# Cross-attention output of batch 0 added to every batch of x

A Trainium2 kernel in raw Bass, and a series of changes to it. Each change is traced through the code, then its result is given.

The kernel projects queries, keys and values of batch 0 in fp32r high and low parts, evacuating each PSUM bank with the Scalar engine, the Vector engine or both, then walks four blocks of 128 query rows with 16 heads each. Per head, PE forms scores three heads ahead, the Vector engine takes the negated maximum, the Scalar engine exponentiates with row sums, PE transposes the probabilities, and every four heads `weigh_values` sums one group of `att_t`. `turn_back` transposes the groups into `att_ps`, `normalize` divides by the row sums into both `att` and `att_ps`, and the Vector engine and Pool add the result to eight groups of four batches held in SBUF slots. Row block 0 is finished in two column halves, so there are five units in all. Counting semaphores order everything between engines, and the sync engine loads, stores and reloads the slots by those counts.

## The reference

~~~python
import numpy as np
import jax
import jax.numpy as jnp
def _softmax(x, axis=-1):
    return jax.nn.softmax(x, axis=axis)
def _gelu(x):
    return jax.nn.gelu(x, approximate=True)
def _silu(x):
    return jax.nn.silu(x)
def _sigmoid(x):
    return jax.nn.sigmoid(x)
def _layernorm(x, axis=-1, eps=1e-05):
    m = jnp.mean(x, axis=axis, keepdims=True)
    v = jnp.var(x, axis=axis, keepdims=True)
    return (x - m) / jnp.sqrt(v + eps)
def _scatter_add(tgt, idx, src, axis=0):
    return tgt.at[idx].add(src)
def _segment_sum(src, seg, n):
    return jax.ops.segment_sum(src, seg, n)
kernel_name = 'mk_xattn_seq_d1_seqx_r2_4e2fd5'
def setup_inputs(seed: int=0):
    np.random.seed(seed)
    _w = jnp.asarray
    def _rec_inputs():
        import jax
        import jax.numpy as jnp
        _rk = jax.random.key(seed)
        x = 7.22e-05 + 1 * jax.random.normal(jax.random.fold_in(_rk, 1), (32, 512, 512), jnp.float32)
        _lenS = 512 - jax.random.randint(jax.random.fold_in(_rk, 7), (32,), 0, max(1, 512 // 4) + 1, jnp.int32)
        _lenS2 = 512 - jax.random.randint(jax.random.fold_in(_rk, 8), (32,), 0, max(1, 512 // 4) + 1, jnp.int32)
        _ctx_1024P = jax.random.normal(jax.random.fold_in(_rk, 11), (32, 16, 512), jnp.float32)
        _ctx_1024c = jax.random.dirichlet(jax.random.fold_in(_rk, 511), 0.3 * jnp.ones((16,), jnp.float32), (32, 512))
        _ctx_1024t = jnp.einsum('bsk,bkd->bsd', _ctx_1024c, _ctx_1024P)
        _ctx_1024t = _ctx_1024t * jax.lax.rsqrt(jnp.mean(jnp.square(_ctx_1024t)) + 1e-12) * 0.953939
        ctx_1024 = 4.13588e-05 + 0.999923 * (_ctx_1024t + 0.3 * jax.random.normal(jax.random.fold_in(_rk, 611), (32, 512, 512), jnp.float32))
        return (x, ctx_1024)
    x, ctx_1024 = _rec_inputs()
    def _L0_xattn_setup():
        import jax, jax.numpy as jnp
        import numpy as np
        NH = 16
        key = jax.random.key(seed)
        ks = jax.random.split(key, 5)
        B, N, D = (4, 1024, 512)
        return {'tgt': jax.random.normal(ks[0], (B, N, D), dtype=jnp.float32), 'memory': jax.random.normal(ks[1], (B, N, D), dtype=jnp.float32), 'Wq': jax.random.normal(ks[2], (D, D), dtype=jnp.float32) * (1.0 / np.sqrt(D)), 'Wk': jax.random.normal(ks[3], (D, D), dtype=jnp.float32) * (1.0 / np.sqrt(D)), 'Wv': jax.random.normal(ks[4], (D, D), dtype=jnp.float32) * (1.0 / np.sqrt(D))}
    _L0_xattn_all = _L0_xattn_setup()
    _L0_xattn_in = {k: v for k, v in _L0_xattn_all.items() if k in ('Wq', 'Wk', 'Wv')}
    del _L0_xattn_all
    return {'x': x, 'ctx_1024': ctx_1024, 'L0_xattn_Wq': _L0_xattn_in['Wq'], 'L0_xattn_Wk': _L0_xattn_in['Wk'], 'L0_xattn_Wv': _L0_xattn_in['Wv']}
def reference(x, ctx_1024, L0_xattn_Wq, L0_xattn_Wk, L0_xattn_Wv):
    import jax
    import jax.numpy as jnp
    def _L0_xattn_ref(tgt, memory, Wq, Wk, Wv):
        import jax, jax.numpy as jnp
        import numpy as np
        NH = 16
        B, N, D = tgt.shape
        dk = D // NH
        scale = 1.0 / np.sqrt(dk)
        q = (tgt @ Wq.T).reshape(B, N, NH, dk).transpose(0, 2, 1, 3)
        k = (memory @ Wk.T).reshape(B, N, NH, dk).transpose(0, 2, 1, 3)
        v = (memory @ Wv.T).reshape(B, N, NH, dk).transpose(0, 2, 1, 3)
        scores = jnp.einsum('bhqd,bhkd->bhqk', q, k) * scale
        probs = jax.nn.softmax(scores, axis=-1)
        att = jnp.einsum('bhqk,bhkd->bhqd', probs, v)
        att = att.transpose(0, 2, 1, 3).reshape(B, N, D)
        tgt2 = att[0]
        return tgt + tgt2
    x = _L0_xattn_ref(x, ctx_1024, L0_xattn_Wq, L0_xattn_Wk, L0_xattn_Wv)
    return x
_drawn_inputs = setup_inputs
def setup_inputs(seed=0):
    import zlib
    import numpy as np
    out = dict(_drawn_inputs(seed))
    spreads = {}
    factors = {}
    for name, (base, spread) in spreads.items():
        noise = np.random.default_rng([zlib.crc32(name.encode()), seed]).standard_normal(out[name].shape)
        drawn = base * np.exp(spread * noise) if base else spread * noise
        out[name] = jnp.asarray(drawn.astype(out[name].dtype))
    for name, factor in factors.items():
        out[name] = (out[name] * factor).astype(out[name].dtype)
    return out
~~~

## The kernel

This version passes the check below.

~~~python
from contextlib import ExitStack
import concourse.bass as bass
from concourse import mybir
F32 = mybir.dt.float32
F32R = mybir.dt.float32r
ALU = mybir.AluOpType
ACT = mybir.ActivationFunctionType
AX_X = mybir.AxisListType.X
P = 128
HEADS = 16
DK = 32
HPG = P // DK
BPG = 4
def cross_attention_add(nc, x, ctx, wq, wk, wv, out):
    B, N, D = x.shape
    T = N // P
    C = D // P
    HG = HEADS // HPG
    G = B // BPG
    RING = G - 1
    HALF = D // 2
    HALF_HEADS, HALF_GROUPS = HEADS // 2, HG // 2
    AHEAD = 3
    MAX_AHEAD = 2
    S_BANKS = AHEAD + 1
    FIRST_BACK = 1
    PT_SLOTS = HPG + 2
    Q_SLOTS = 2 * HPG
    WARM_UP = 8
    SCALE = float(DK) ** -0.5
    HI, LO = 0, 1
    PASSES = ((HI, HI), (HI, LO), (LO, HI))
    DVE_GROUPS = (0, 2, 4)
    POOL_GROUPS = (1, 3, 5, 6, 7)
    assert T == 4 and C == 4 and HG == 4 and N == 512 and D == HEADS * DK
    x_rows = x.rearrange("b (j p) d -> p j b d", p=P)
    out_rows = out.rearrange("b (j p) d -> p j b d", p=P)
    with ExitStack() as stack:
        def sb(name, shape, dtype=F32, where=stack):
            return where.enter_context(nc.sbuf_tensor(name, shape, dtype))
        def sem(name):
            return stack.enter_context(nc.semaphore(name))
        x_first = sb("x_first", [P, T, BPG, D])
        CTX_RAW, WV_RAW, X0_T, WK_T, W_T, CTX_T = RING - 3, RING - 2, RING - 1, RING + 1, RING + 3, RING + 5
        with ExitStack() as early:
            sb("x_slots", [P, X0_T, BPG, D], where=early)
            x0_t = sb("x0_t", [P, 2, C, N], F32R, where=early)
            wk_t = sb("wk_t", [P, 2, C, D], F32R, where=early)
            w_t = sb("w_t", [P, 2, C, D], F32R, where=early)
            ctx_t = sb("ctx_t", [P, 2, C, N], F32R, where=early)
            wq_raw = sb("wq_raw", [P, C, D], where=early)
            wk_raw = sb("wk_raw", [P, C, D], where=early)
        ring = sb("ring", [P, 2 * RING, BPG, D])
        probs = sb("probs", [P, 2, N])
        probs_t = sb("probs_t", [P, PT_SLOTS, T, P])
        ctx_raw, wv_raw = ring[:, CTX_RAW, :, :], ring[:, WV_RAW, :, :]
        ident = sb("ident", [P, P])
        q_t = sb("q_t", [P, HG, N])
        q_diag = sb("q_diag", [P, 2, Q_SLOTS, P], F32R)
        k_t = sb("k_t", [P, 2, HG, N], F32R)
        v = sb("v", [P, T, D])
        att_t = sb("att_t", [P, HG, P])
        att = sb("att", [P, D])
        neg_max = sb("neg_max", [P, HEADS])
        row_sum = sb("row_sum", [P, HEADS])
        recip = sb("recip", [P, HEADS])
        bank = stack.enter_context(nc.psum_tensor("bank", [P, 8, 512], F32))
        PT_BANK, ATT_T_BANK, ATT_BANK = S_BANKS, S_BANKS + 2, S_BANKS + 3
        att_t_ps = bank[:, ATT_T_BANK, :].rearrange("p (g n) -> p g n", g=HG)
        att_ps = bank[:, ATT_BANK, :]
        ctx_loaded, wk_loaded, x0_loaded, wq_loaded, wv_loaded = (
            sem(n) for n in ("ctx_loaded", "wk_loaded", "x0_left_loaded", "wq_first_loaded", "wv_loaded"))
        wq_rest_loaded, x0_right_loaded = sem("wq_rest_loaded"), sem("x0_right_loaded")
        first_loaded, first_rest_loaded = sem("first_loaded"), sem("first_rest_loaded")
        loaded = [None] + [sem(f"loaded{g}") for g in range(1, G)]
        added = [sem(f"added{g}") for g in range(G)]
        stored = [sem(f"stored{g}") for g in range(G)]
        ident_ready, q_zeroed = sem("ident_ready"), sem("q_zeroed")
        bank_filled, dve_evacuated, act_evacuated = sem("bank_filled"), sem("dve_evacuated"), sem("act_evacuated")
        q_hi_ready, q_lo_ready = sem("q_hi_ready"), sem("q_lo_ready")
        scores_ready, max_ready, exp_ready = sem("scores_ready"), sem("max_ready"), sem("exp_ready")
        transposed, probs_t_ready = sem("transposed"), sem("probs_t_ready")
        att_t_summed, att_t_ready = sem("att_t_summed"), sem("att_t_ready")
        att_back, recip_ready, att_ready, att_ps_ready = (
            sem("att_back"), sem("recip_ready"), sem("att_ready"), sem("att_ps_ready"))
        STEPS = (["warm up", "wq_t", "wq_t", "warm up", "x0_t", "x0_t", "x0_t", "x0_t", "queries", "wq_t", "queries", "wq_t"]
                 + ["wk_t", "wk_t", "queries", "wk_t", "wk_t", "ctx_t", "queries", "ctx_t", "ctx_t", "ctx_t"]
                 + ["keys", "wv_t", "wv_t", "keys", "wv_t", "wv_t", "keys", "lay out queries", "keys"]
                 + ["values", "values", "first scores", "values", "values"])
        VALUES_BANK = S_BANKS
        EVACUATION = {"queries": "act", "values": "dve"}
        jobs, job_bank, jobs_of, steps = [], [], {}, []
        for what in STEPS:
            if what in ("warm up", "lay out queries", "first scores"):
                steps.append(what)
            else:
                i = len(jobs_of.setdefault(what, []))
                jobs_of[what].append(len(jobs))
                steps.append(len(jobs))
                job_bank.append(VALUES_BANK + i if what == "values" else len(jobs) % 8)
                jobs.append((what, i, EVACUATION.get(what, "split")))
        last_job = {what: numbers[-1] + 1 for what, numbers in jobs_of.items()}
        OPERANDS = {"queries": ("x0_t", "wq_t"), "keys": ("ctx_t", "wk_t"), "values": ("ctx_t", "wv_t")}
        by_act = [how in ("split", "act") for *_, how in jobs]
        by_dve = [how in ("split", "dve") for *_, how in jobs]
        def emptied(eng, n):
            eng.wait_ge(act_evacuated, sum(by_act[:n]))
            eng.wait_ge(dve_evacuated, sum(by_dve[:n]))
        def job_dest(n):
            kind, i, how = jobs[n]
            if how == "split":
                to = {"wq_t": w_t, "x0_t": x0_t, "wk_t": wk_t, "ctx_t": ctx_t, "wv_t": w_t, "keys": k_t}[kind]
                if kind in ("wq_t", "wk_t"):
                    return to[:, HI, :, i * P:(i + 1) * P], to[:, LO, :, i * P:(i + 1) * P]
                return to[:, HI, i, :], to[:, LO, i, :]
            return q_t[:, i, :] if kind == "queries" else v[:, i, :]
        def as_dest(ps, dest):
            return ps.rearrange("p (c n) -> p c n", n=P) if len(dest.shape) == 3 else ps
        def unit(j, half=1):
            return j + half
        def unit_cols(j, half):
            return slice(half * HALF, (half + 1) * HALF) if isinstance(j, int) and j == 0 else slice(0, D)
        def x_slot(j, g, cols=slice(0, D)):
            if g == 0:
                return x_first[:, j, :, cols]
            return ring[:, (j % 2) * RING + (g - 1), :, cols]
        def laid_out_at(more):
            return [h for h in range(HPG // 2, HEADS, HPG) if h + Q_SLOTS < HEADS or more]
        block = stack.enter_context(nc.Block())
        @block.sync
        def _(sp):
            def load(j, g):
                sp.dma_start(x_slot(j, g), x_rows[:, j, g * BPG:(g + 1) * BPG, :]).then_inc(loaded[g], 16)
            def store(j, g, half=1):
                sp.wait_ge(added[g], unit(j, half) + 1)
                cols = unit_cols(j, half)
                sp.dma_start(out_rows[:, j, g * BPG:(g + 1) * BPG, cols], x_slot(j, g, cols)).then_inc(stored[g], 16)
            def reload(j, g):
                sp.wait_ge(stored[g], (unit(j) + 1) * 16)
                sp.wait_ge(loaded[g], (j + 2) * 16)
                load(j + 2, g)
            wq_rows = wq.rearrange("(t p) d -> p t d", p=P)
            sp.dma_start(wq_raw[:, 0:2, :], wq_rows[:, 0:2, :]).then_inc(wq_loaded, 16)
            for cols, loads in ((slice(0, HALF), x0_loaded), (slice(HALF, D), x0_right_loaded)):
                sp.dma_start(x_first[:, :, 0, cols], x_rows[:, :, 0, cols]).then_inc(loads, 16)
            sp.dma_start(wq_raw[:, 2:, :], wq_rows[:, 2:, :]).then_inc(wq_rest_loaded, 16)
            for rows, to, loads in ((wk, wk_raw, wk_loaded), (ctx[0], ctx_raw, ctx_loaded), (wv, wv_raw, wv_loaded)):
                sp.dma_start(to[:, :, :], rows.rearrange("(t p) d -> p t d", p=P)).then_inc(loads, 16)
            held_until = {CTX_RAW: last_job["ctx_t"], WV_RAW: last_job["wv_t"], X0_T: last_job["queries"],
                          X0_T + 1: last_job["queries"], WK_T: last_job["keys"], WK_T + 1: last_job["keys"]}
            sp.dma_start(x_first[:, 0, 1:BPG, :], x_rows[:, 0, 1:BPG, :]).then_inc(first_loaded, 16)
            for g in range(1, CTX_RAW + 1):
                load(0, g)
            for j in range(1, T):
                sp.dma_start(x_first[:, j, 1:BPG, :], x_rows[:, j, 1:BPG, :]).then_inc(first_rest_loaded, 16)
            for g in range(CTX_RAW + 1, G):
                sp.wait_ge(bank_filled, held_until[g - 1])
                load(0, g)
            for g in range(1, G):
                sp.wait_ge(bank_filled, held_until.get(RING + g - 1, len(jobs)))
                sp.wait_ge(loaded[g], 16)
                load(1, g)
            for g in range(G):
                store(0, g, 0)
            LAG = 2
            for j in range(2):
                for g in range(G):
                    store(j, g)
                    if g - LAG >= 1:
                        reload(j, g - LAG)
                for g in range(G - LAG, G):
                    reload(j, g)
            with sp.Fori(2, T) as j:
                for g in range(G):
                    store(j, g)
            for g in range(G):
                sp.wait_ge(stored[g], (unit(T - 1) + 1) * 16)
        @block.gpsimd
        def _(pool):
            nc.gpsimd.memset(ident[:, :], 0.0).then_inc(ident_ready, 1)
            pool.wait_ge(ident_ready, 1)
            nc.gpsimd.affine_select(out=ident[:, :], in_=ident[:, :], compare_op=ALU.not_equal, fill=1.0, base=0,
                                    pattern=[[-1, P]], channel_multiplier=1).then_inc(ident_ready, 1)
            nc.gpsimd.memset(q_diag[:, :, :, :].bitcast(F32), 0.0).then_inc(q_zeroed, 1)
            def add_unit(j, half=1):
                cols = unit_cols(j, half)
                pool.wait_ge(att_ready, unit(j, half) + 1)
                for g in POOL_GROUPS:
                    pool.wait_ge(loaded[g], (j + 1) * 16)
                    xs = x_slot(j, g, cols)
                    a = att[:, cols]
                    nc.gpsimd.tensor_tensor(xs, xs, a.unsqueeze(1).to_broadcast([P, BPG, a.shape[1]]),
                                            ALU.add).then_inc(added[g], 1)
            add_unit(0, 0)
            add_unit(0, 1)
            with pool.Fori(1, T) as j:
                add_unit(j)
        @block.tensor
        def _(pe):
            mm = nc.tensor.matmul
            inputs = {("wq_t", 0): wq_loaded, ("wq_t", 2): wq_rest_loaded, ("x0_t", 0): x0_loaded,
                      ("x0_t", C // 2): x0_right_loaded, ("wk_t", 0): wk_loaded, ("ctx_t", 0): ctx_loaded,
                      ("wv_t", 0): wv_loaded}
            raws = {"wq_t": wq_raw, "x0_t": x_first[:, :, 0, :], "wk_t": wk_raw, "ctx_t": ctx_raw, "wv_t": wv_raw}
            def project(n):
                kind, i, _ = jobs[n]
                ps = bank[:, job_bank[n], :]
                if (kind, i) in inputs:
                    pe.wait_ge(inputs[kind, i], 16)
                users = [m + 1 for m in range(n) if job_bank[m] == job_bank[n]]
                if users:
                    emptied(pe, users[-1])
                if kind in raws:
                    for m in range(T):
                        t, c = (i, m) if kind in ("wq_t", "wk_t") else (m, i)
                        last = nc.tensor.transpose(ps[:, m * P:(m + 1) * P], raws[kind][:, t, c * P:(c + 1) * P], ident[:, :])
                else:
                    chunk = slice(i * P, (i + 1) * P)
                    for c in range(C):
                        a_job, b_job = (jobs_of[operand] for operand in OPERANDS[kind])
                        b_job = b_job[c if kind == "values" else i]
                        if i == 0 or c == 0:
                            emptied(pe, max(a_job[c], b_job) + 1)
                        for a, b in PASSES:
                            left, right = {"queries": (w_t[:, a, c, chunk], x0_t[:, b, c, :]),
                                           "keys": (wk_t[:, a, c, chunk], ctx_t[:, b, c, :]),
                                           "values": (ctx_t[:, a, c, chunk], w_t[:, b, c, :])}[kind]
                            last = mm(ps, left, right,
                                      start=(c == 0 and (a, b) == PASSES[0]), stop=(c == C - 1 and (a, b) == PASSES[-1]))
                last.then_inc(bank_filled, 1)
            def scores(j, h):
                g = h // HPG
                if h % HPG == 0:
                    pe.wait_ge(q_lo_ready, j * HG + g + 1)
                for a, b in PASSES:
                    last = mm(bank[:, h % S_BANKS, :], q_diag[:, a, h % Q_SLOTS, :], k_t[:, b, g, :],
                              start=((a, b) == PASSES[0]), stop=((a, b) == PASSES[-1]))
                last.then_inc(scores_ready, 1)
            def weigh_values(j, g):
                pe.wait_ge(probs_t_ready, j * HEADS + (g + 1) * HPG)
                if isinstance(j, int) and j == 0 and g == 0:
                    emptied(pe, len(jobs))
                else:
                    pe.wait_ge(att_t_ready, j * HG + g)
                for t in range(T):
                    for i in range(HPG):
                        h = g * HPG + i
                        last = mm(att_t_ps[i * DK:(i + 1) * DK, g, :], v[:, t, h * DK:(h + 1) * DK],
                                  probs_t[:, h % PT_SLOTS, t, :], start=(t == 0), stop=(t == T - 1),
                                  tile_position=(0, i * DK))
                last.then_inc(att_t_summed, 1)
            def turn_back(j, groups, half=1):
                pe.wait_ge(att_t_ready, j * HG + groups.stop)
                if not (isinstance(j, int) and unit(j, half) == 0):
                    pe.wait_ge(added[DVE_GROUPS[-1]], unit(j, half))
                for g in groups:
                    last = nc.tensor.transpose(att_ps[:, g * P:(g + 1) * P], att_t[:, g, :], ident[:, :])
                last.then_inc(att_back, 1)
            def heads(j, more):
                for h in range(HEADS):
                    pe.wait_ge(exp_ready, j * HEADS + h + 1)
                    for t in range(T):
                        last = nc.tensor.transpose(bank[:, PT_BANK + h % 2, t * P:(t + 1) * P],
                                                   probs[:, h % 2, t * P:(t + 1) * P], ident[:, :])
                    last.then_inc(transposed, 1)
                    if isinstance(j, int) and j == 0 and h == HALF_HEADS + FIRST_BACK:
                        turn_back(0, range(0, HALF_GROUPS), 0)
                    if h + AHEAD < HEADS:
                        scores(j, h + AHEAD)
                    elif more:
                        scores(j + 1, h + AHEAD - HEADS)
                    if h % HPG == 0 and h > 0:
                        weigh_values(j, h // HPG - 1)
                weigh_values(j, HG - 1)
            pe.wait_ge(ident_ready, 2)
            for what in steps:
                if what == "warm up":
                    for _ in range(WARM_UP):
                        nc.tensor.transpose(bank[:, 7, 0:P], ident[:, :], ident[:, :])
                elif what == "first scores":
                    emptied(pe, last_job["keys"])
                    for h in range(AHEAD):
                        scores(0, h)
                elif isinstance(what, int):
                    project(what)
            emptied(pe, jobs_of["values"][1] + 1)
            heads(0, True)
            turn_back(0, range(HALF_GROUPS, HG))
            with pe.Fori(1, T - 1) as j:
                heads(j, True)
                turn_back(j, range(HG))
            heads(T - 1, False)
            turn_back(T - 1, range(HG))
        @block.scalar
        def _(act):
            def empty(n):
                if by_act[n]:
                    act.wait_ge(bank_filled, n + 1)
                    ps = bank[:, job_bank[n], :]
                    if jobs[n][0] == "queries":
                        nc.scalar.mul(job_dest(n), ps, SCALE).then_inc(act_evacuated, 1)
                    else:
                        high, _ = job_dest(n)
                        nc.scalar.copy(high, as_dest(ps, high)).then_inc(act_evacuated, 1)
            def query_high(j, g):
                for i in range(HPG):
                    rows = slice(i * DK, (i + 1) * DK)
                    last = nc.scalar.copy(q_diag[rows, HI, (g * HPG + i) % Q_SLOTS, :], q_t[rows, g, bass.ds(j * P, P)])
                last.then_inc(q_hi_ready, 1)
            def copy_transposed(j, h):
                act.wait_ge(transposed, j * HEADS + h + 1)
                nc.scalar.copy(probs_t[:, h % PT_SLOTS, :, :],
                               bank[:, PT_BANK + h % 2, :].rearrange("p (t n) -> p t n", t=T)).then_inc(probs_t_ready, 1)
            def heads(j, more):
                for h in range(HEADS):
                    act.wait_ge(max_ready, j * HEADS + h + 1)
                    nc.scalar.activation(probs[:, h % 2, :], bank[:, h % S_BANKS, :], ACT.Exp, bias=neg_max[:, h:h + 1],
                                         scale=1.0, accum_out=row_sum[:, h:h + 1]).then_inc(exp_ready, 1)
                    if h > 0:
                        copy_transposed(j, h - 1)
                    if h in laid_out_at(more):
                        g = (h + Q_SLOTS) // HPG
                        act.wait_ge(scores_ready, j * HEADS + (g - 1) * HPG)
                        query_high(j + g // HG, g % HG)
                copy_transposed(j, HEADS - 1)
            for what in steps:
                if what == "lay out queries":
                    act.wait_ge(q_zeroed, 1)
                    act.wait_ge(act_evacuated, sum(by_act[:last_job["queries"]]))
                    for g in range(Q_SLOTS // HPG):
                        query_high(0, g)
                elif isinstance(what, int):
                    empty(what)
            with act.Fori(0, T - 1) as j:
                heads(j, True)
            heads(T - 1, False)
        @block.vector
        def _(dve):
            def empty(n):
                if by_dve[n]:
                    ps = bank[:, job_bank[n], :]
                    if jobs[n][-1] == "split":
                        high, low = job_dest(n)
                        dve.wait_ge(act_evacuated, sum(by_act[:n + 1]))
                        nc.vector.tensor_tensor(low, as_dest(ps, low), high.bitcast(F32),
                                                ALU.subtract).then_inc(dve_evacuated, 1)
                    else:
                        dve.wait_ge(bank_filled, n + 1)
                        nc.vector.tensor_copy(job_dest(n), ps).then_inc(dve_evacuated, 1)
            def query_low(j, g):
                dve.wait_ge(q_hi_ready, j * HG + g + 1)
                for i in range(HPG):
                    rows, slot = slice(i * DK, (i + 1) * DK), (g * HPG + i) % Q_SLOTS
                    last = nc.vector.tensor_tensor(q_diag[rows, LO, slot, :], q_t[rows, g, bass.ds(j * P, P)],
                                                   q_diag[rows, HI, slot, :].bitcast(F32), ALU.subtract)
                last.then_inc(q_lo_ready, 1)
            def head_max(j, h):
                dve.wait_ge(scores_ready, j * HEADS + h + 1)
                nc.vector.tensor_reduce(neg_max[:, h:h + 1], bank[:, h % S_BANKS, :], AX_X, ALU.max,
                                        negate=True).then_inc(max_ready, 1)
            def invert_sums(j, g):
                dve.wait_ge(exp_ready, j * HEADS + (g + 1) * HPG)
                cols = slice(g * HPG, (g + 1) * HPG)
                nc.vector.reciprocal(recip[:, cols], row_sum[:, cols]).then_inc(recip_ready, 1)
            def copy_att_t(j, g):
                dve.wait_ge(att_t_summed, j * HG + g + 1)
                nc.vector.tensor_copy(att_t[:, g, :], att_t_ps[:, g, :]).then_inc(att_t_ready, 1)
            def normalize(j, half=1):
                cols = unit_cols(j, half)
                hs = slice(cols.start // DK, cols.stop // DK)
                dve.wait_ge(att_back, unit(j, half) + 1)
                dve.wait_ge(recip_ready, j * HG + hs.stop // HPG)
                if j > 0:
                    dve.wait_ge(added[POOL_GROUPS[-1]], unit(j, half))
                back = att_ps[:, cols].rearrange("p (h d) -> p h d", d=DK)
                inverse = recip[:, hs].unsqueeze(2).to_broadcast([P, hs.stop - hs.start, DK])
                nc.vector.tensor_tensor(att[:, cols].rearrange("p (h d) -> p h d", d=DK), back, inverse,
                                        ALU.mult).then_inc(att_ready, 1)
                nc.vector.tensor_tensor(back, back, inverse, ALU.mult).then_inc(att_ps_ready, 1)
            def add(j, g, half=1):
                cols = unit_cols(j, half)
                dve.wait_ge(att_ps_ready, unit(j, half) + 1)
                if g == 0:
                    if isinstance(j, int) and j == 0:
                        dve.wait_ge(first_loaded, 16)
                    else:
                        dve.wait_ge(first_rest_loaded, (T - 1) * 16)
                else:
                    dve.wait_ge(loaded[g], (j + 1) * 16)
                xs = x_slot(j, g, cols)
                a = att_ps[:, cols]
                nc.vector.tensor_tensor(xs, xs, a.unsqueeze(1).to_broadcast([P, BPG, a.shape[1]]),
                                        ALU.add).then_inc(added[g], 1)
            def heads(j, more, adds):
                adds = list(adds)
                for h in range(MAX_AHEAD, HEADS):
                    if adds and h % 2 == 0:
                        add(*adds.pop(0))
                    head_max(j, h)
                    if h % HPG == 2 and h > HPG:
                        invert_sums(j, h // HPG - 1)
                    if (h - AHEAD) % HPG == 0 and h > AHEAD:
                        copy_att_t(j, (h - AHEAD) // HPG - 1)
                    if h - AHEAD in laid_out_at(more):
                        g = (h - AHEAD + Q_SLOTS) // HPG
                        query_low(j + g // HG, g % HG)
                    if j == 0 and h == HALF_HEADS + FIRST_BACK + AHEAD - 1:
                        normalize(0, 0)
                        adds = [(0, g, 0) for g in DVE_GROUPS]
                while adds:
                    add(*adds.pop(0))
                invert_sums(j, HG - 1)
                if more:
                    for h in range(MAX_AHEAD):
                        head_max(j + 1, h)
                    query_low(j + 1, HALF_GROUPS - 1)
                copy_att_t(j, HG - 1)
            for what in steps:
                if what == "lay out queries":
                    for g in range(Q_SLOTS // HPG):
                        query_low(0, g)
                elif what == "first scores":
                    for h in range(MAX_AHEAD):
                        head_max(0, h)
                elif isinstance(what, int):
                    empty(what)
            heads(0, True, [])
            normalize(0)
            for j in range(1, T):
                heads(j, j + 1 < T, [(j - 1, g) for g in DVE_GROUPS])
                normalize(j)
            for g in DVE_GROUPS:
                add(T - 1, g)
_INS = ["x", "ctx_1024", "L0_xattn_Wq", "L0_xattn_Wk", "L0_xattn_Wv"]
def kernel(**inputs):
    import numpy as _np
    import concourse.bacc as _bacc
    from concourse import mybir as _mybir
    from concourse.bass_utils import run_bass_kernel_spmd as _run
    nc = _bacc.Bacc("TRN2", target_bir_lowering=False, num_devices=1)
    arrays, args = {}, []
    for name in _INS:
        a = _np.ascontiguousarray(inputs[name])
        arrays[f"in_{name}_dram"] = a
        args.append(nc.dram_tensor(f"in_{name}_dram", a.shape, _mybir.dt.from_np(a.dtype), kind="ExternalInput").ap())
    shape = arrays["in_x_dram"].shape
    out = nc.dram_tensor("out_0_dram", shape, _mybir.dt.float32, kind="ExternalOutput").ap()
    cross_attention_add(nc, *args, out)
    r = _run(nc, [arrays], core_ids=[0])
    return r.results[0]["out_0_dram"]
~~~

## The check

Each version is built for the chip and then run in the instruction-level simulator with its race detector on. The run must end, and the outputs must be finite and agree with the reference within bounds. A version can fail by a data race (a PSUM bank conflict among them), a semaphore race, a deadlock, NaN or inf, wrong values, a read of memory that it has not written, or a refusal by the build. The simulator fills memory that was never written with NaN and refuses most reads of bytes that still belong to an earlier tile.

## Change 1, to the kernel above

~~~diff
--- before.py
+++ after.py
@@ -30,8 +30,10 @@
     SCALE = float(DK) ** -0.5
     HI, LO = 0, 1
     PASSES = ((HI, HI), (HI, LO), (LO, HI))
-    DVE_GROUPS = (0, 2, 4)
-    POOL_GROUPS = (1, 3, 5, 6, 7)
+    DVE_GROUPS = (0, 2, 4, 6)
+    POOL_GROUPS = (1, 3, 5, 7)
+    FIRST_DVE_GROUPS = (0, 2, 4)
+    FIRST_POOL_GROUPS = (1, 3, 5, 6, 7)
     assert T == 4 and C == 4 and HG == 4 and N == 512 and D == HEADS * DK
     x_rows = x.rearrange("b (j p) d -> p j b d", p=P)
     out_rows = out.rearrange("b (j p) d -> p j b d", p=P)
@@ -185,7 +187,7 @@
             def add_unit(j, half=1):
                 cols = unit_cols(j, half)
                 pool.wait_ge(att_ready, unit(j, half) + 1)
-                for g in POOL_GROUPS:
+                for g in POOL_GROUPS if half else FIRST_POOL_GROUPS:
                     pool.wait_ge(loaded[g], (j + 1) * 16)
                     xs = x_slot(j, g, cols)
                     a = att[:, cols]
@@ -252,7 +254,8 @@
             def turn_back(j, groups, half=1):
                 pe.wait_ge(att_t_ready, j * HG + groups.stop)
                 if not (isinstance(j, int) and unit(j, half) == 0):
-                    pe.wait_ge(added[DVE_GROUPS[-1]], unit(j, half))
+                    last_group = FIRST_DVE_GROUPS[-1] if isinstance(j, int) and j == 0 else DVE_GROUPS[-1]
+                    pe.wait_ge(added[last_group], unit(j, half))
                 for g in groups:
                     last = nc.tensor.transpose(att_ps[:, g * P:(g + 1) * P], att_t[:, g, :], ident[:, :])
                 last.then_inc(att_back, 1)
@@ -406,7 +409,7 @@
                         query_low(j + g // HG, g % HG)
                     if j == 0 and h == HALF_HEADS + FIRST_BACK + AHEAD - 1:
                         normalize(0, 0)
-                        adds = [(0, g, 0) for g in DVE_GROUPS]
+                        adds = [(0, g, 0) for g in FIRST_DVE_GROUPS]
                 while adds:
                     add(*adds.pop(0))
                 invert_sums(j, HG - 1)
~~~

The change moves batch group 6 from the Pool engine's adds to the Vector engine's for every unit except the first left half, which keeps the old split through FIRST_DVE_GROUPS and FIRST_POOL_GROUPS. Two things are to be checked: whether each count of added[6] that store waits for identifies the add of the columns it stores, and whether the added waits in turn_back cover every Vector read of att_ps.

`added[6]` gets its first +1 from Pool: `add_unit(0, 0)` walks `FIRST_POOL_GROUPS` once `att_ready` is 1 and `loaded[6]` is 16. Its next +1, for columns 256 to 511 of row block 0, comes from the Vector engine's `add(0, 6)`, which waits for `att_ps_ready` at 2 and `loaded[6]` at 16. `normalize(0)` raises `att_ps_ready` to 2; `if j > 0:` skips its `added` wait, and it needs `att_back` at 2. The `turn_back` behind that count picks group 4 as `last_group` and waits for `added[4]` at 1, a Vector add.

No wait on this chain looks at a Pool add, so the Vector increment can land before Pool reaches group 6. `store(0, 6, 0)` waits for `added[6]` at 1, which either increment meets. Met by the Vector one, it sends out columns 0 to 255 without their add.

The `att_ps` waits do hold. `added[4]` at 1 follows the last left-half Vector add, and for j from 1 up `added[6]` at j + 1 needs Pool's one and j Vector adds. The store's count remains a semaphore race.

Verdict: it fails with a semaphore race.

Result: the version failed with a semaphore race.

~~~text
SemaphoreRace: DVE (I-1986) increments semaphore 122:added6 from 1 to 2 and is not ordered after SP (I-107)'s wait for it >= 1, which can be met by Pool (I-329) (incremented it to 1) and also by this update: on hardware the wait may pass after either.
~~~

## Change 2, to the kernel above

~~~diff
--- before.py
+++ after.py
@@ -30,8 +30,8 @@
     SCALE = float(DK) ** -0.5
     HI, LO = 0, 1
     PASSES = ((HI, HI), (HI, LO), (LO, HI))
-    DVE_GROUPS = (0, 2, 4)
-    POOL_GROUPS = (1, 3, 5, 6, 7)
+    DVE_GROUPS = (0, 2, 4, 6)
+    POOL_GROUPS = (1, 3, 5, 7)
     assert T == 4 and C == 4 and HG == 4 and N == 512 and D == HEADS * DK
     x_rows = x.rearrange("b (j p) d -> p j b d", p=P)
     out_rows = out.rearrange("b (j p) d -> p j b d", p=P)
@@ -83,7 +83,7 @@
         att_t_summed, att_t_ready = sem("att_t_summed"), sem("att_t_ready")
         att_back, recip_ready, att_ready, att_ps_ready = (
             sem("att_back"), sem("recip_ready"), sem("att_ready"), sem("att_ps_ready"))
-        STEPS = (["warm up", "wq_t", "wq_t", "warm up", "x0_t", "x0_t", "x0_t", "x0_t", "queries", "wq_t", "queries", "wq_t"]
+        STEPS = (["warm up", "wq_t", "warm up", "x0_t", "x0_t", "x0_t", "x0_t", "queries", "wq_t", "wq_t", "queries", "wq_t"]
                  + ["wk_t", "wk_t", "queries", "wk_t", "wk_t", "ctx_t", "queries", "ctx_t", "ctx_t", "ctx_t"]
                  + ["keys", "wv_t", "wv_t", "keys", "wv_t", "wv_t", "keys", "lay out queries", "keys"]
                  + ["values", "values", "first scores", "values", "values"])
@@ -139,11 +139,10 @@
                 sp.wait_ge(stored[g], (unit(j) + 1) * 16)
                 sp.wait_ge(loaded[g], (j + 2) * 16)
                 load(j + 2, g)
-            wq_rows = wq.rearrange("(t p) d -> p t d", p=P)
-            sp.dma_start(wq_raw[:, 0:2, :], wq_rows[:, 0:2, :]).then_inc(wq_loaded, 16)
+            sp.dma_start(wq_raw[:, 0, :], wq[0:P, :]).then_inc(wq_loaded, 16)
             for cols, loads in ((slice(0, HALF), x0_loaded), (slice(HALF, D), x0_right_loaded)):
                 sp.dma_start(x_first[:, :, 0, cols], x_rows[:, :, 0, cols]).then_inc(loads, 16)
-            sp.dma_start(wq_raw[:, 2:, :], wq_rows[:, 2:, :]).then_inc(wq_rest_loaded, 16)
+            sp.dma_start(wq_raw[:, 1:, :], wq[P:, :].rearrange("(t p) d -> p t d", p=P)).then_inc(wq_rest_loaded, 16)
             for rows, to, loads in ((wk, wk_raw, wk_loaded), (ctx[0], ctx_raw, ctx_loaded), (wv, wv_raw, wv_loaded)):
                 sp.dma_start(to[:, :, :], rows.rearrange("(t p) d -> p t d", p=P)).then_inc(loads, 16)
             held_until = {CTX_RAW: last_job["ctx_t"], WV_RAW: last_job["wv_t"], X0_T: last_job["queries"],
@@ -198,7 +197,7 @@
         @block.tensor
         def _(pe):
             mm = nc.tensor.matmul
-            inputs = {("wq_t", 0): wq_loaded, ("wq_t", 2): wq_rest_loaded, ("x0_t", 0): x0_loaded,
+            inputs = {("wq_t", 0): wq_loaded, ("wq_t", 1): wq_rest_loaded, ("x0_t", 0): x0_loaded,
                       ("x0_t", C // 2): x0_right_loaded, ("wk_t", 0): wk_loaded, ("ctx_t", 0): ctx_loaded,
                       ("wv_t", 0): wv_loaded}
             raws = {"wq_t": wq_raw, "x0_t": x_first[:, :, 0, :], "wk_t": wk_raw, "ctx_t": ctx_raw, "wv_t": wv_raw}
@@ -263,14 +262,14 @@
                         last = nc.tensor.transpose(bank[:, PT_BANK + h % 2, t * P:(t + 1) * P],
                                                    probs[:, h % 2, t * P:(t + 1) * P], ident[:, :])
                     last.then_inc(transposed, 1)
-                    if isinstance(j, int) and j == 0 and h == HALF_HEADS + FIRST_BACK:
-                        turn_back(0, range(0, HALF_GROUPS), 0)
                     if h + AHEAD < HEADS:
                         scores(j, h + AHEAD)
                     elif more:
                         scores(j + 1, h + AHEAD - HEADS)
                     if h % HPG == 0 and h > 0:
                         weigh_values(j, h // HPG - 1)
+                    if isinstance(j, int) and j == 0 and h == HALF_HEADS + FIRST_BACK:
+                        turn_back(0, range(0, HALF_GROUPS), 0)
                 weigh_values(j, HG - 1)
             pe.wait_ge(ident_ready, 2)
             for what in steps:
@@ -283,7 +282,7 @@
                         scores(0, h)
                 elif isinstance(what, int):
                     project(what)
-            emptied(pe, jobs_of["values"][1] + 1)
+            emptied(pe, len(jobs))
             heads(0, True)
             turn_back(0, range(HALF_GROUPS, HG))
             with pe.Fori(1, T - 1) as j:
@@ -300,8 +299,7 @@
                     if jobs[n][0] == "queries":
                         nc.scalar.mul(job_dest(n), ps, SCALE).then_inc(act_evacuated, 1)
                     else:
-                        high, _ = job_dest(n)
-                        nc.scalar.copy(high, as_dest(ps, high)).then_inc(act_evacuated, 1)
+                        nc.scalar.copy(job_dest(n)[HI], ps).then_inc(act_evacuated, 1)
             def query_high(j, g):
                 for i in range(HPG):
                     rows = slice(i * DK, (i + 1) * DK)
@@ -370,7 +368,7 @@
                 hs = slice(cols.start // DK, cols.stop // DK)
                 dve.wait_ge(att_back, unit(j, half) + 1)
                 dve.wait_ge(recip_ready, j * HG + hs.stop // HPG)
-                if j > 0:
+                if unit(j, half) > 0:
                     dve.wait_ge(added[POOL_GROUPS[-1]], unit(j, half))
                 back = att_ps[:, cols].rearrange("p (h d) -> p h d", d=DK)
                 inverse = recip[:, hs].unsqueeze(2).to_broadcast([P, hs.stop - hs.start, DK])
@@ -394,8 +392,6 @@
             def heads(j, more, adds):
                 adds = list(adds)
                 for h in range(MAX_AHEAD, HEADS):
-                    if adds and h % 2 == 0:
-                        add(*adds.pop(0))
                     head_max(j, h)
                     if h % HPG == 2 and h > HPG:
                         invert_sums(j, h // HPG - 1)
@@ -404,9 +400,11 @@
                     if h - AHEAD in laid_out_at(more):
                         g = (h - AHEAD + Q_SLOTS) // HPG
                         query_low(j + g // HG, g % HG)
-                    if j == 0 and h == HALF_HEADS + FIRST_BACK + AHEAD - 1:
+                    if j == 0 and h == HALF_HEADS + FIRST_BACK + AHEAD:
                         normalize(0, 0)
                         adds = [(0, g, 0) for g in DVE_GROUPS]
+                    if adds and (h % 3 == 0 or j == 0):
+                        add(*adds.pop(0))
                 while adds:
                     add(*adds.pop(0))
                 invert_sums(j, HG - 1)
~~~

The change moves group 6 to the Vector engine, splits the wq load after its first row block, reorders early jobs, shifts turn_back, normalize and adds, and drops as_dest from the scalar copy. Two things are to be checked: whether scalar.copy accepts ps against each job_dest shape and keeps the element order, and whether turn_back and normalize(0, 0) wait only on work already reachable on other engines.

For `wq_t` and `wk_t`, `job_dest(n)[HI]` is four runs of 128 columns; `ps` is 512 columns in a row. Transpose m fills `ps[:, m * P:(m + 1) * P]`, and elements 128m to 128m + 127 of the destination are chunk m. In the Trainium skill, "SBUF — State Buffer" gives each operand its own start address and step and count pairs. Both sides walk 512 elements in the same order, so chunk m receives transpose m.

At h = 9 PE has already issued `weigh_values(0, 1)` and `scores(0, 12)` when `turn_back` waits for `att_t_ready` at 2. The Vector engine supplies that with `copy_att_t(0, 1)` at h = 11, whose `head_max` needs 12 scores. At h = 12 `head_max` needs 13, which exist. `normalize(0, 0)` then wants `att_back` at 1 and `recip_ready` at 2, raised at h = 6 and 10; unit 0 skips the `added` wait.

Left adds follow at h = 12 to 15, so `added[6]`, now raised by the Vector engine alone and in order, reaches 1 for the right-half `turn_back`; later row blocks issue the four adds at h = 3, 6, 9 and 12. Pool's left add of group 7 meets the new wait in `normalize(0)`. Job `("wq_t", 1)` waits for the DMA carrying row blocks 1 to 3.

Verdict: it passes the check.

Result: the version passed the check.

## Change 3, to the kernel above

~~~diff
--- before.py
+++ after.py
@@ -26,7 +26,6 @@
     FIRST_BACK = 1
     PT_SLOTS = HPG + 2
     Q_SLOTS = 2 * HPG
-    WARM_UP = 8
     SCALE = float(DK) ** -0.5
     HI, LO = 0, 1
     PASSES = ((HI, HI), (HI, LO), (LO, HI))
@@ -64,6 +63,7 @@
         neg_max = sb("neg_max", [P, HEADS])
         row_sum = sb("row_sum", [P, HEADS])
         recip = sb("recip", [P, HEADS])
+        zeros = att_t[:, 0, :]
         bank = stack.enter_context(nc.psum_tensor("bank", [P, 8, 512], F32))
         PT_BANK, ATT_T_BANK, ATT_BANK = S_BANKS, S_BANKS + 2, S_BANKS + 3
         att_t_ps = bank[:, ATT_T_BANK, :].rearrange("p (g n) -> p g n", g=HG)
@@ -75,7 +75,7 @@
         loaded = [None] + [sem(f"loaded{g}") for g in range(1, G)]
         added = [sem(f"added{g}") for g in range(G)]
         stored = [sem(f"stored{g}") for g in range(G)]
-        ident_ready, q_zeroed = sem("ident_ready"), sem("q_zeroed")
+        zeros_ready, ident_ready, q_zeroed = sem("zeros_ready"), sem("ident_ready"), sem("q_zeroed")
         bank_filled, dve_evacuated, act_evacuated = sem("bank_filled"), sem("dve_evacuated"), sem("act_evacuated")
         q_hi_ready, q_lo_ready = sem("q_hi_ready"), sem("q_lo_ready")
         scores_ready, max_ready, exp_ready = sem("scores_ready"), sem("max_ready"), sem("exp_ready")
@@ -83,7 +83,7 @@
         att_t_summed, att_t_ready = sem("att_t_summed"), sem("att_t_ready")
         att_back, recip_ready, att_ready, att_ps_ready = (
             sem("att_back"), sem("recip_ready"), sem("att_ready"), sem("att_ps_ready"))
-        STEPS = (["warm up", "wq_t", "wq_t", "warm up", "x0_t", "x0_t", "x0_t", "x0_t", "queries", "wq_t", "queries", "wq_t"]
+        STEPS = (["warm up", "wq_t", "wq_t", "warm up", "x0_t", "x0_t", "warm up", "x0_t", "x0_t", "queries", "wq_t", "queries", "wq_t"]
                  + ["wk_t", "wk_t", "queries", "wk_t", "wk_t", "ctx_t", "queries", "ctx_t", "ctx_t", "ctx_t"]
                  + ["keys", "wv_t", "wv_t", "keys", "wv_t", "wv_t", "keys", "lay out queries", "keys"]
                  + ["values", "values", "first scores", "values", "values"])
@@ -205,6 +205,8 @@
             def project(n):
                 kind, i, _ = jobs[n]
                 ps = bank[:, job_bank[n], :]
+                if n == 0:
+                    pe.wait_ge(ident_ready, 2)
                 if (kind, i) in inputs:
                     pe.wait_ge(inputs[kind, i], 16)
                 users = [m + 1 for m in range(n) if job_bank[m] == job_bank[n]]
@@ -272,11 +274,12 @@
                     if h % HPG == 0 and h > 0:
                         weigh_values(j, h // HPG - 1)
                 weigh_values(j, HG - 1)
-            pe.wait_ge(ident_ready, 2)
+            WARM_UP = [16, 4, 4]
+            pe.wait_ge(zeros_ready, 1)
             for what in steps:
                 if what == "warm up":
-                    for _ in range(WARM_UP):
-                        nc.tensor.transpose(bank[:, 7, 0:P], ident[:, :], ident[:, :])
+                    for _ in range(WARM_UP.pop(0)):
+                        mm(bank[:, 7, 0:P], zeros, zeros, start=True, stop=True)
                 elif what == "first scores":
                     emptied(pe, last_job["keys"])
                     for h in range(AHEAD):
@@ -394,17 +397,17 @@
             def heads(j, more, adds):
                 adds = list(adds)
                 for h in range(MAX_AHEAD, HEADS):
-                    if adds and h % 2 == 0:
-                        add(*adds.pop(0))
                     head_max(j, h)
                     if h % HPG == 2 and h > HPG:
                         invert_sums(j, h // HPG - 1)
-                    if (h - AHEAD) % HPG == 0 and h > AHEAD:
-                        copy_att_t(j, (h - AHEAD) // HPG - 1)
+                    if h % HPG == 0 and h > HPG:
+                        copy_att_t(j, h // HPG - 2)
                     if h - AHEAD in laid_out_at(more):
                         g = (h - AHEAD + Q_SLOTS) // HPG
                         query_low(j + g // HG, g % HG)
-                    if j == 0 and h == HALF_HEADS + FIRST_BACK + AHEAD - 1:
+                    if adds and h % 3 == 0:
+                        add(*adds.pop(0))
+                    if isinstance(j, int) and j == 0 and h == HALF_HEADS + FIRST_BACK + AHEAD:
                         normalize(0, 0)
                         adds = [(0, g, 0) for g in DVE_GROUPS]
                 while adds:
@@ -415,6 +418,7 @@
                         head_max(j + 1, h)
                     query_low(j + 1, HALF_GROUPS - 1)
                 copy_att_t(j, HG - 1)
+            nc.vector.memset(zeros, 0.0).then_inc(zeros_ready, 1)
             for what in steps:
                 if what == "lay out queries":
                     for g in range(Q_SLOTS // HPG):
~~~

The change warms the Tensor engine with matmuls on zeros, an alias of att_t[:, 0, :], adds a third warm-up, and alters when the Vector engine issues copy_att_t, adds and normalize(0, 0). Two things are to be checked: whether the warm-ups finish with zeros and bank 7 before either is reused, and whether every att_t_ready count awaited by turn_back and weigh_values comes from a reachable copy_att_t.

`nc.vector.memset(zeros, 0.0)` is the Vector engine's first instruction, and PE waits for `zeros_ready` before any warm-up. The next writer of `att_t[:, 0, :]` is `copy_att_t(0, 0)`, which waits for `att_t_summed` at 1, raised by a matmul queued behind all 24 warm-ups; TensorE completes matmuls in program order. Bank 7 next belongs to job 7, a `wq_t` queued after the third warm-up. That place holds.

At h = 9 PE calls `turn_back(0, range(0, HALF_GROUPS), 0)` before `scores(0, 12)` and waits for `att_t_ready` at 2. Scores exist for heads 0 to 11, a count of 12. On the Vector engine `copy_att_t(j, h // HPG - 2)` copies group 0 at h = 8 and group 1 at h = 12. At h = 12 `head_max` is issued first and needs `scores_ready` at 13. PE waits for the group 1 copy, the copy stands behind `head_max(0, 12)`, and that waits for scores PE issues after `turn_back`.

Group 2 would need h = 16, so `weigh_values(0, 3)` could never see `att_t_ready` at 3; it lies behind this circle on PE.

Verdict: it deadlocks.

Result: the version deadlocked.

~~~text
DeadlockException: Deadlock detected!
simulate(): machine quiescent with 43 timeline(s) still parked — deadlock:
  core 0 I-1686: parked on SemWait { wait: SyncWait { sync_type: semaphore, id: 143, ant_name: Some("transposed"), wait_mode: sem_ge_reg, wait_value: None, wait_reg: Some("Activation_tmp_1644") }, receive_overhead_ns: 8 }
  core 0 I-1688: parked on DeviceAcquire { device: Engine { engine: Activation, component: WAIT_STAGE }, role: OTHER, parts: DeviceParts { mask: 65535, mode: 0 } }
  core 0 I-1928: parked on SemWait { wait: SyncWait { sync_type: semaphore, id: 140, ant_name: Some("scores_ready"), wait_mode: sem_ge_imm, wait_value: Some(13), wait_reg: None }, receive_overhead_ns: 7 }
[cut]
~~~

## Change 4, to the kernel above

~~~diff
--- before.py
+++ after.py
@@ -26,7 +26,7 @@
     FIRST_BACK = 1
     PT_SLOTS = HPG + 2
     Q_SLOTS = 2 * HPG
-    WARM_UP = 8
+    WARM_UP = 13
     SCALE = float(DK) ** -0.5
     HI, LO = 0, 1
     PASSES = ((HI, HI), (HI, LO), (LO, HI))
@@ -83,7 +83,7 @@
         att_t_summed, att_t_ready = sem("att_t_summed"), sem("att_t_ready")
         att_back, recip_ready, att_ready, att_ps_ready = (
             sem("att_back"), sem("recip_ready"), sem("att_ready"), sem("att_ps_ready"))
-        STEPS = (["warm up", "wq_t", "wq_t", "warm up", "x0_t", "x0_t", "x0_t", "x0_t", "queries", "wq_t", "queries", "wq_t"]
+        STEPS = (["warm up", "wq_t", "wq_t", "x0_t", "x0_t", "x0_t", "x0_t", "queries", "wq_t", "queries", "wq_t"]
                  + ["wk_t", "wk_t", "queries", "wk_t", "wk_t", "ctx_t", "queries", "ctx_t", "ctx_t", "ctx_t"]
                  + ["keys", "wv_t", "wv_t", "keys", "wv_t", "wv_t", "keys", "lay out queries", "keys"]
                  + ["values", "values", "first scores", "values", "values"])
@@ -370,7 +370,7 @@
                 hs = slice(cols.start // DK, cols.stop // DK)
                 dve.wait_ge(att_back, unit(j, half) + 1)
                 dve.wait_ge(recip_ready, j * HG + hs.stop // HPG)
-                if j > 0:
+                if unit(j, half) > 0:
                     dve.wait_ge(added[POOL_GROUPS[-1]], unit(j, half))
                 back = att_ps[:, cols].rearrange("p (h d) -> p h d", d=DK)
                 inverse = recip[:, hs].unsqueeze(2).to_broadcast([P, hs.stop - hs.start, DK])
@@ -394,13 +394,11 @@
             def heads(j, more, adds):
                 adds = list(adds)
                 for h in range(MAX_AHEAD, HEADS):
-                    if adds and h % 2 == 0:
-                        add(*adds.pop(0))
                     head_max(j, h)
                     if h % HPG == 2 and h > HPG:
                         invert_sums(j, h // HPG - 1)
-                    if (h - AHEAD) % HPG == 0 and h > AHEAD:
-                        copy_att_t(j, (h - AHEAD) // HPG - 1)
+                    if h % HPG == 0 and h > HPG:
+                        copy_att_t(j, h // HPG - 2)
                     if h - AHEAD in laid_out_at(more):
                         g = (h - AHEAD + Q_SLOTS) // HPG
                         query_low(j + g // HG, g % HG)
~~~

The change uses one warm-up of thirteen transposes, makes normalize wait on added for the right half of row block 0, leaves adds to the closing loop, and moves copy_att_t to heads divisible by HPG. Two things are to be checked: whether copy_att_t covers every group by when turn_back and weigh_values need att_t_ready, and whether the late adds raise added without a circular wait.

In the Vector loop `copy_att_t(j, h // HPG - 2)` runs for h = 8 and h = 12, copying groups 0 and 1. `normalize(0, 0)` stays at h == HALF_HEADS + FIRST_BACK + AHEAD - 1, which is 11, and waits for `att_back` at 1. That increment comes from PE's `turn_back(0, range(0, HALF_GROUPS), 0)` at h = 9, which first waits for `att_t_ready` at 2. The count is 1, from the copy at h = 8, and the second copy stands at h = 12, behind `normalize(0, 0)` on the Vector queue. PE waits for the copy, and the Vector engine waits for PE.

The late adds form no circle of their own. `while adds:` follows `head_max(0, 15)`, whose scores PE issues at h = 12, so `added[4]` could reach 1 before the right-half `turn_back` wants it. Pool's group 7 add, wanted by `normalize(0)`, needs only `att_ready` at 1 and the loads of Pool's groups.

Group 2 is copied at no h, since 16 is outside the loop, so `weigh_values(0, 3)` could never see `att_t_ready` at 3. PE stops at h = 9, before that wait.

Verdict: it deadlocks.

Result: the version deadlocked.

~~~text
DeadlockException: Deadlock detected!
simulate(): machine quiescent with 41 timeline(s) still parked — deadlock:
  core 0 I-1674: parked on SemWait { wait: SyncWait { sync_type: semaphore, id: 142, ant_name: Some("transposed"), wait_mode: sem_ge_reg, wait_value: None, wait_reg: Some("Activation_tmp_1632") }, receive_overhead_ns: 8 }
  core 0 I-1676: parked on DeviceAcquire { device: Engine { engine: Activation, component: WAIT_STAGE }, role: OTHER, parts: DeviceParts { mask: 65535, mode: 0 } }
  core 0 I-1915: parked on SemWait { wait: SyncWait { sync_type: semaphore, id: 146, ant_name: Some("att_back"), wait_mode: sem_ge_imm, wait_value: Some(1), wait_reg: None }, receive_overhead_ns: 11 }
[cut]
~~~
